# A change to a kernel

A Trainium2 kernel in raw Bass. Each change is traced through the code before it is run; then its result is given, and at the end why.

## The inputs

The reference program's inputs, by name, type and shape:

~~~text
L0_attn_x: float32 [1, 2048, 128]
L0_attn_Wq: float32 [128, 1024]
L0_attn_bq: float32 [1024]
L0_attn_Wk: float32 [128, 1024]
L0_attn_bk: float32 [1024]
L0_attn_Wv: float32 [128, 1024]
L0_attn_bv: float32 [1024]
L0_attn_Wo: float32 [1024, 128]
L0_attn_bo: float32 [128]
L0_ffn_gate_w: float32 [128, 8]
L0_ffn_w1: float32 [8, 128, 512]
L0_ffn_b1: float32 [8, 512]
L0_ffn_w2: float32 [8, 512, 128]
L0_ffn_b2: float32 [8, 128]
~~~

## The kernel

This version passes the check below. Parts that the changes do not touch are left out, as marked.

~~~python
import math
from contextlib import ExitStack
import numpy as np
import concourse.bass as bass
from concourse import mybir
ALU = mybir.AluOpType
ACT = mybir.ActivationFunctionType
AX = mybir.AxisListType
F32 = mybir.dt.float32
F32R = mybir.dt.float32r
U32 = mybir.dt.uint32
I32 = mybir.dt.int32
P = 128
T, D = 2048, 128
H, DH = 16, 64
HD = H * DH
E, F = 8, 512
EPS = 1e-5
DEN_MIN = 1e-6
NC = T // P
SC = 4
NS = NC // SC
ST = SC * P
NP = H // 2
VW = DH + 1
CS = 2 * VW
GH = 4
NG = H // GH
FB = F // P
QK_JOBS = 2 * NP
V_JOBS = 2 * SC
K_JOBS = 2 * SC
GROUPS = SC * NG
PH = 2 * GH
PAIRS = GROUPS // 2
V_AT = {2 * _m + 2: _m for _m in range(V_JOBS - 1)}
K_ORDER = ((0, 0), (1, 0), (2, 0), (0, 1), (1, 1), (2, 1), (3, 0), (3, 1))
K_AT = {6: 0, 8: 1, 10: 2, 11: 3, 12: 4, 14: 5, 15: 6}
COMB_AT, BIAS_AT, BIAS_AFTER = 7, 9, 4
OT_AT, WO_AT, YT_AT, GATE_AT = 3, 5, 11, 14
STATS_AFTER, NORM_AFTER, NORMED_AFTER, YLOW_AFTER, BEST_AFTER = 1, 2, 3, 5, 6
TB = P
UNITS = tuple((i, range(SC)) for i in range(NS - 1)) + ((NS - 1, range(2)), (NS - 1, range(2, SC)))
NU = len(UNITS)
def full_after(tokens):
    return -(-(2 * tokens - E * (TB - 1)) // TB)
TABLES = (2, 4)
FIRST = (0, full_after(T - SC * P))
NB = (2 * T + E * (TB - 1)) // TB
COUNT = (FIRST[1], NB - FIRST[1])
PITCH = 2 * T
PLACES = E * PITCH - T
ROW = D + 2
QC = E * T // TB
BR = T // P
SPREAD = ((0, 4), (4, 8))
ONE_Q, FULL_Q, START_Q, E_Q, AT_Q = 48, 56, 57, 58, 59
YR, ZR, WR, XR = 10, 8, 6, 4
def moe_block(nc, x, Wq, bq, Wk, bk, Wv, bv, Wo, bo, gate_w, w1, b1, w2, b2,
              c_rot, c_pair, c_ident, c_small, c_tri, c_ids, out, ybuf, zbuf):
    with ExitStack() as ctx:
        def sb(name, shape, dt=F32):
            return ctx.enter_context(nc.sbuf_tensor(name, shape, dt))
        def sem(name):
            return ctx.enter_context(nc.semaphore(name))
        ps = ctx.enter_context(nc.psum_tensor("ps", [P, 8, 512], F32))
        x_sb = sb("x_sb", [P, NC, D])
        wo_sb = sb("wo_sb", [P, NP, D])
        gate_sb = sb("gate_sb", [P, E])
        gate_hi = sb("gate_hi", [P, E], F32R)
        gate_lo = sb("gate_lo", [P, E], F32R)
        brows = sb("brows", [2 * NP, P])
        bcols = sb("bcols", [P, 2 * NP])
        b1q = sb("b1q", [QC, F])
        bv_all = sb("bv_all", [P, HD])
        bo_all = sb("bo_all", [P, D])
        b2_sb = sb("b2_sb", [P, D])
        rot = sb("rot", [P, 4, NC])
        pair = sb("pair", [P, SC, P])
        ident = sb("ident", [P, P])
        small = sb("small", [P, 64])
        iota = small[:, 0:E]
        tri = sb("tri", [P, 2, P], F32R)
        ids = sb("ids", [P, 2, NC], U32)
        blank = sb("blank", [P, BR, ROW])
        neg_half = sb("neg_half", [P, NC])
        mv = sb("mv", [P, NC, 2])
        st6 = sb("st6", [P, NC, 6])
        rstd = sb("rstd", [P, NC])
        veps = sb("veps", [P, NC])
        xh = sb("xh", [P, SC, D])
        xT_hi = sb("xT_hi", [P, ST], F32R)
        xT_lo = sb("xT_lo", [P, ST], F32R)
        cs4 = sb("cs4", [P, 4, SC])
        am = sb("am", [P, 2, 2, PH // 2, P])
        state = sb("state", [P, NP, CS])
        tcs = sb("tcs", [P, 2, H, VW])
        rden = sb("rden", [P, 2, H])
        dmax = sb("dmax", [P, 2, H])
        on = sb("on", [P, 2, H, DH])
        oT = sb("oT", [P, 2, NP, P])
        mv2 = sb("mv2", [P, SC, 2])
        st62 = sb("st62", [P, SC, 6])
        rstd2 = sb("rstd2", [P, SC])
        veps2 = sb("veps2", [P, SC])
        yr = sb("yr", [P, 2, SC, ROW])
        yT_hi = sb("yT_hi", [P, ST], F32R)
        yT_lo = sb("yT_lo", [P, ST], F32R)
        lg = sb("lg", [P, SC, E])
        top = sb("top", [P, SC, E])
        idx = sb("idx", [P, SC, E], U32)
        idxf = sb("idxf", [P, SC, 2])
        warm = sb("warm", [P, 1])
        holder = sb("holder", [P, 1])
        gap = sb("gap", [P, SC])
        th = sb("th", [P, SC])
        hot = sb("hot", [P, 2, SC, E])
        hotw = sb("hotw", [P, 2, SC, E])
        any2 = sb("any2", [P, SC, E], F32R)
        cnt = sb("cnt", [P, E])
        pos = sb("pos", [P, SC, E])
        sel = sb("sel", [P, 2, SC, E])
        slot = sb("slot", [P, 2, SC], U32)
        nq8 = sb("nq8", [QC, E])
        nq = sb("nq", [QC, 1])
        ex = [sb(f"ex{k}", [QC, 2], F32R) for k in range(len(TABLES))]
        free = sb("free", [QC, 2])
        early = sb("early", [QC, 2])
        match = sb("match", [QC, NB])
        b1t = sb("b1t", [P, FB, NB])
        tab = sb("tab", [1, 2, NB], I32)
        comb = sb("comb", [P, SC, E])
        combT = sb("combT", [P, SC, P])
        yb = [sb(f"yb{k}", [P, ROW]) for k in range(3)]
        w1b = [sb(f"w1b{k}", [P, F]) for k in range(2)]
        xb = sb("xb", [P, XR, P])
        acc = x_sb
        attn = ExitStack()
        def sb_attn(name, shape, dt=F32):
            return attn.enter_context(nc.sbuf_tensor(name, shape, dt))
        W = sb_attn("W", [P, 6, HD], F32R)
        w_hi = [W[:, 2 * k, :] for k in range(3)]
        w_lo = [W[:, 2 * k + 1, :] for k in range(3)]
        qT = sb_attn("qT", [P, NP, ST])
        kT = sb_attn("kT", [P, NP, ST])
        kn = sb_attn("kn", [P, SC, HD])
        w_in = [kn[:, k, :] for k in (3, 1, 2)]
        os = sb_attn("os", [P, 2, 2, 2 * CS])
        vb = os[:].rearrange("p a r n -> p (a r n)")[:, 0:HD].rearrange("p (a n) -> p a n", a=2)
        vcs = sb_attn("vcs", [P, SC, H, 2, VW])
        attn.close()
        w2_sb = sb("w2_sb", [P, E, F])
        w1b += [sb(f"w1b{k}", [P, F]) for k in range(2, WR)]
        zin = sb("zin", [P, 2, NC, D])
        hT = sb("hT", [P, 2, FB, P])
        yb += [sb(f"yb{k}", [P, ROW]) for k in range(3, YR)]
        z = sb("z", [P, ZR, D])
        x_in = [sem(f"x_in{k}") for k in range(NS)]
        pair_in = [sem(f"pair_in{c}") for c in range(SC)]
        wl_in = [sem(f"wl_in{k}") for k in range(3)]
        w1_in = [sem(f"w1_in{k}") for k in range(WR)]
        w2_in = sem("w2_in")
        b1_in = sem("b1_in")
        yb_in = [sem(f"yb_in{k}") for k in range(YR)]
        z_out = [sem(f"z_out{k}") for k in range(ZR)]
        zin_in = [sem(f"zin_in{k}") for k in range(NS)]
        tri_in = sem("tri_in")
        blank_out = sem("blank_out")
        y_out = [sem(f"y_out{k}") for k in range(NU)]
        brow_in = sem("brow_in")
        row_in = sem("row_in")
        c_in = sem("c_in")
        stored = sem("stored")
        memsets = sem("memsets")
        bT_ps = sem("bT_ps")
        bT_ok = sem("bT_ok")
        whi_ok = sem("whi_ok")
        wlo_ok = sem("wlo_ok")
        bn1_ok = sem("bn1_ok")
        mv1_ok = sem("mv1_ok")
        var1 = sem("var1")
        rstd1_ok = sem("rstd1_ok")
        xh_ok = sem("xh_ok")
        xT_ps = sem("xT_ps")
        xThi_ok = sem("xThi_ok")
        xTlo_ok = sem("xTlo_ok")
        big_ps = sem("big_ps")
        big_ok = sem("big_ok")
        v_ps = sem("v_ps")
        v_add = sem("v_add")
        v_rot = sem("v_rot")
        kn_ps = sem("kn_ps")
        kn_ok = sem("kn_ok")
        cs_ok = sem("cs_ok")
        vone = sem("vone")
        sc_ps = sem("sc_ps")
        am_ok = sem("am_ok")
        o_ps = sem("o_ps")
        os_ok = sem("os_ok")
        tcs_ok = sem("tcs_ok")
        st_ok = sem("st_ok")
        dmax_ok = sem("dmax_ok")
        rden_ok = sem("rden_ok")
        on_ok = sem("on_ok")
        oT_ps = sem("oT_ps")
        oT_ok = sem("oT_ok")
        wo_ps = sem("wo_ps")
        x2_open = sem("x2_open")
        x2_ok = sem("x2_ok")
        bn2_ok = sem("bn2_ok")
        mv2_ok = sem("mv2_ok")
        var2 = sem("var2")
        rstd2_ok = sem("rstd2_ok")
        yh_ok = sem("yh_ok")
        yT_ps = sem("yT_ps")
        yThi_ok = sem("yThi_ok")
        yTlo_ok = sem("yTlo_ok")
        lg_ps = sem("lg_ps")
        lg_ok = sem("lg_ok")
        top_ok = sem("top_ok")
        gap_ok = sem("gap_ok")
        th_ok = sem("th_ok")
        idx_ok = sem("idx_ok")
        idxf_ok = sem("idxf_ok")
        wts_ok = sem("wts_ok")
        hot_ok = sem("hot_ok")
        hotw_ok = sem("hotw_ok")
        any_ok = sem("any_ok")
        comb_ok = sem("comb_ok")
        cT_ps = sem("cT_ps")
        cT_ok = sem("cT_ok")
        b2_ps = sem("b2_ps")
        acc0_ok = sem("acc0_ok")
        tri_ok = sem("tri_ok")
        rows_ok = sem("rows_ok")
        rank_ps = sem("rank_ps")
        sel_ok = sem("sel_ok")
        pos_ok = sem("pos_ok")
        cnt_ok = sem("cnt_ok")
        slot_ok = sem("slot_ok")
        nq8_ok = sem("nq8_ok")
        nq_ok = sem("nq_ok")
        ex_ok = sem("ex_ok")
        early_ok = sem("early_ok")
        free_ok = sem("free_ok")
        pre_ps = sem("pre_ps")
        match_ok = sem("match_ok")
        tab_ps = sem("tab_ps")
        tab_ok = sem("tab_ok")
        xb_ps = sem("xb_ps")
        xb_ok = sem("xb_ok")
        h_ps = sem("h_ps")
        h_ok = sem("h_ok")
# ... lines 254 to 283 left out
            def pair_in_next(i, c):
                sp.wait_ge(am_ok, i * PAIRS + (c + 1) * 2)
                sp.dma_start(pair[:, c, :], c_pair[:, (i + 1) * SC + c, :]).then_inc(pair_in[c], 16)
            def blank_next(e):
                sp.dma_start(ybuf[e * PITCH:e * PITCH + T, :].rearrange("(p s) w -> p (s w)", p=P),
                             blank[:].rearrange("p s w -> p (s w)")).then_inc(blank_out, 16)
# ... lines 290 to 311 left out
            def load_block(b):
                if b >= YR:
                    sp.wait_ge(z_out[(b - YR) % ZR], 16 * ((b - YR) // ZR + 1))
                at = sp.value_load(tab[0:1, 1, b:b + 1], min_val=0, max_val=PLACES)
                sp.dma_start(yb[b % YR][:], ybuf[bass.ds(at, TB), :]).then_inc(yb_in[b % YR], 16)
                if b >= WR:
                    sp.wait_ge(h_ps, 2 * (b - WR) + 2)
                sp.dma_start(w1b[b % WR][:], w1[bass.ds(at // PITCH, 1), :, :].rearrange("e p n -> p (e n)")
                             ).then_inc(w1_in[b % WR], 16)
            def unit_landed(u):
                sp.wait_ge(y_out[u], 16 * 2 * len(UNITS[u][1]))
# ... lines 323 to 344 left out
        def _(pool):
# ... lines 346 to 349 left out
            def first_root(k):
                pool.wait_ge(var1, k + 1)
                pool.tensor_tensor(rstd[:, k * SC:(k + 1) * SC], veps[:, k * SC:(k + 1) * SC],
                                   neg_half[:, 0:SC], ALU.pow).then_inc(rstd1_ok, 1)
# ... lines 354 to 360 left out
            def normalise(i, c):
                pool.wait_ge(rden_ok, i * SC + c + 1)
                if c >= 2:
                    pool.wait_ge(oT_ps, i * 2 * SC + 2 * (c - 1))
                pool.tensor_tensor(on[:, c % 2, :, :], tcs[:, c % 2, :, 0:DH],
                                   rden[:, c % 2, :, None].broadcast_to([P, H, DH]), ALU.mult
                                   ).then_inc(on_ok, 1)
            def open_residual(i):
                pool.wait_ge(xh_ok, (i + 1) * SC)
                tile = x_sb[:, i * SC:(i + 1) * SC, :]
                pool.tensor_tensor(tile, tile, bo_all[:, None, :].broadcast_to([P, SC, D]), ALU.add).then_inc(x2_open, 1)
            def root(u):
                n = len(UNITS[u][1])
                pool.wait_ge(var2, u + 1)
                pool.tensor_tensor(rstd2[:, 0:n], veps2[:, 0:n], neg_half[:, 0:n], ALU.pow).then_inc(rstd2_ok, 1)
            def second_rows(u):
                i, cs = UNITS[u]
                here = slice(cs[0], cs[-1] + 1)
                if 1 <= u <= NS - 1:
                    pool.wait_ge(y_out[u - 1], 16 * 2 * SC)
                pool.tensor_copy(yr[:, :, here, D].bitcast(U32), ids[:, :, i * SC + cs[0]:i * SC + cs[-1] + 1])
                pool.wait_ge(yh_ok, u + 1)
                pool.tensor_copy(yr[:, 1, here, 0:D], yr[:, 0, here, 0:D]).then_inc(rows_ok, 1)
            def rows_out(u, m):
                cs = UNITS[u][1]
                if m == 0:
                    pool.wait_ge(rows_ok, u + 1)
                    pool.wait_ge(slot_ok, u + 1)
                    pool.wait_ge(wts_ok, u + 1)
                    if u == 0:
                        pool.wait_ge(blank_out, 16 * (E + 1))
                k, c = m // len(cs), cs[m % len(cs)]
                pool.indirect_dma_start(ybuf, bass.IndirectOffsetOnAxis(ap=slot[:, k, c:c + 1], axis=0),
                                        yr[:, k, c, :], None).then_inc(y_out[u], 16)
            def attention(i):
                if i >= 1:
                    root(i - 1)
                    second_rows(i - 1)
                for c in range(SC):
                    if i >= 1 and c < 2:
                        pool.wait_ge(oT_ps, (i - 1) * 2 * SC + 2 * (c + SC - 1))
                    if i == 0 and c == 1:
                        pool.wait_ge(tri_ok, 1)
                    if c == 0:
                        if i == 0:
                            pool.wait_ge(c_in, 16 * 4)
                        open_residual(i)
                    normalise(i, c)
                    if i == NS - 1 and c == 2:
                        root(NS - 1)
                    if i >= 1 and c < len(SPREAD):
                        for m in range(*SPREAD[c]):
                            rows_out(i - 1, m)
            def results_out(b):
                pool.wait_ge(z_ok, b + 1)
                pool.indirect_dma_start(zbuf, bass.IndirectOffsetOnAxis(ap=yb[b % YR][:, D:D + 1].bitcast(U32), axis=0),
                                        z[:, b % ZR, :], None, bounds_check=2 * T - 1, oob_is_err=False).then_inc(z_out[b % ZR], 16)
# ... lines 418 to 447 left out
            def turn_out(i, c):
                for half in range(2):
                    act.wait_ge(oT_ps, i * 2 * SC + 2 * c + half + 1)
                    act.activation(oT[:, c % 2, half * 4:half * 4 + 4, :],
                                   ps[:, 6 + half, :].rearrange("p (a b) -> p a b", b=P), ACT.Copy
                                   ).then_inc(oT_ok, 1)
            def front(i, tail):
                def keys(m):
                    act.wait_ge(kn_ps, i * K_JOBS + m + 1)
                    c, half = K_ORDER[m]
                    act.activation(kn[:, c, half * 512:half * 512 + 512], ps[:, 5, :], ACT.Copy).then_inc(kn_ok, 1)
                for j in range(QK_JOBS):
                    if j in K_AT:
                        keys(K_AT[j])
                    dst = (kT if j < NP else qT)[:, j % NP, :]
                    col = (NP if j < NP else 0) + j % NP
                    act.wait_ge(big_ps, i * QK_JOBS + j + 1)
                    act.activation(dst, ps[:, j % 4, :], ACT.Relu, bias=bcols[:, col:col + 1]).then_inc(big_ok, 1)
                    if tail and j == OT_AT:
                        turn_out(i - 1, SC - 1)
                    if tail and j == YT_AT:
                        y_turned(i - 1, 6)
                    if i >= 2 and j == COMB_AT:
                        comb_turned(i - 2)
                keys(K_JOBS - 1)
            def y_turned(u, bank):
                n = len(UNITS[u][1]) * P
                act.wait_ge(yT_ps, u + 1)
                act.activation(yT_hi[:, 0:n], ps[:, bank, 0:n], ACT.Copy).then_inc(yThi_ok, 1)
            def share(u):
                cs = UNITS[u][1]
                act.wait_ge(gap_ok, u + 1)
                act.activation(th[:, cs[0]:cs[-1] + 1], gap[:, cs[0]:cs[-1] + 1], ACT.Tanh, scale=0.5).then_inc(th_ok, 1)
            def x_turned(i):
                act.wait_ge(xT_ps, i + 1)
                act.activation(xT_hi[:], ps[:, 6, :], ACT.Copy).then_inc(xThi_ok, 1)
            def comb_turned(i):
                act.wait_ge(cT_ps, i + 1)
                if i >= 1:
                    act.wait_ge(b2_ps, i)
                act.wait_ge(memsets, 4)
                act.activation(combT[0:E, :, :], ps[0:E, 7, :].rearrange("p (a b) -> p a b", b=P), ACT.Copy).then_inc(cT_ok, 1)
            def out_sums(i, n):
                act.wait_ge(o_ps, i * GROUPS + n + 1)
                if n == 0:
                    act.wait_ge(v_rot, i * V_JOBS + V_JOBS)
                if n >= 2:
                    act.wait_ge(tcs_ok, i * GROUPS + n - 1)
                act.activation(os[:, n % 2, :, 0:CS], ps[:, 2 + 2 * (n % 2):4 + 2 * (n % 2), CS:2 * CS],
                               ACT.Copy).then_inc(os_ok, 1)
            def attention(i, tail):
                for n in range(GROUPS - 2):
                    c, g = n // NG, n % NG
                    if g == 2 and c >= 1:
                        turn_out(i, c - 1)
                    out_sums(i, n)
                    if tail and n == 1:
                        share(i - 1)
                    if i == 0 and n == 1:
                        act.wait_ge(tri_in, 16 * 2)
                        act.activation(tri[:].rearrange("p s (h d) -> p (s h) d", d=DH), on[:, 1, 0:4, :], ACT.Copy
                                       ).then_inc(tri_ok, 1)
                    if n == GROUPS - 5 and i + 1 < NS:
                        x_turned(i + 1)
                turn_out(i, SC - 2)
            def last_pair(i):
                out_sums(i, GROUPS - 2)
                out_sums(i, GROUPS - 1)
# ... lines 516 to 521 left out
            def hidden(b):
                if b == 0:
                    act.wait_ge(tab_ok, 1)
                if b == FIRST[1]:
                    act.wait_ge(tab_ok, 2)
                if b >= 2:
                    act.wait_ge(z_ps, b - 1)
                for f in range(FB):
                    if f % 2 == 0:
                        act.wait_ge(h_ps, b * 2 + f // 2 + 1)
                    act.activation(hT[:, b % 2, f, :], ps[:, b % 2 * 2 + f // 2, f % 2 * P:f % 2 * P + P], ACT.Gelu,
                                   bias=b1t[:, f, b:b + 1]).then_inc(h_ok, 1)
# ... lines 534 to 559 left out
        def _(dve):
            def norm1_stats(k):
                dve.wait_ge(x_in[k], 16)
                for c in range(k * SC, (k + 1) * SC):
                    last = dve.bn_stats(st6[:, c, :], x_sb[:, c, :])
                last.then_inc(bn1_ok, 1)
                dve.wait_ge(bn1_ok, k + 1)
                for c in range(k * SC, (k + 1) * SC):
                    last = dve.bn_aggr(mv[:, c, :], st6[:, c, :])
                last.then_inc(mv1_ok, 1)
                dve.wait_ge(mv1_ok, k + 1)
                dve.tensor_scalar(veps[:, k * SC:(k + 1) * SC], mv[:, k * SC:(k + 1) * SC, 1], EPS, None, ALU.add
                                  ).then_inc(var1, 1)
            def normed(i):
                for c in range(SC):
                    dve.tensor_scalar(xh[:, c, :], x_sb[:, i * SC + c, :],
                                      mv[:, i * SC + c, 0:1], rstd[:, i * SC + c:i * SC + c + 1],
                                      ALU.subtract, ALU.mult).then_inc(xh_ok, 1)
            def low_half(k, count):
                dve.wait_ge(whi_ok, count)
                dve.tensor_tensor(w_lo[k][:], w_in[k], f32(w_hi[k][:]), ALU.subtract).then_inc(wlo_ok, 1)
            def angles(i):
                dve.tensor_copy(cs4[:], rot[:, :, i * SC:(i + 1) * SC]).then_inc(cs_ok, 1)
            def x_low(i):
                dve.wait_ge(xThi_ok, i + 1)
                dve.tensor_tensor(xT_lo[:], ps[:, 6, :], f32(xT_hi[:]), ALU.subtract).then_inc(xTlo_ok, 1)
            def ones_columns(i):
                dve.wait_ge(cs_ok, i + 1)
                for c in range(SC):
                    for s in range(2):
                        last = dve.tensor_copy(vcs[:, c, :, s, DH], cs4[:, s, c:c + 1].broadcast_to([P, H]))
                last.then_inc(vone, 1)
# ... lines 592 to 605 left out
            def front(i, tail):
                angles(i)
                ones_columns(i)
                for m in range(V_JOBS):
                    if m == V_JOBS - 1:
                        if not tail:
                            dve.wait_ge(c_in, 16 * 4)
                        masked(i, 0)
                    if not tail and 4 <= m < NS + 3:
                        norm1_stats(m - 3)
                    values(i, m, tail)
                    if not tail and m == 0:
                        low_half(0, 3)
                        dve.wait_ge(whi_ok, 4)
                        dve.tensor_tensor(gate_lo[:], gate_sb[:], f32(gate_hi[:]), ALU.subtract).then_inc(wlo_ok, 1)
                    if tail and m == STATS_AFTER:
                        norm2_stats(i - 1)
                    if tail and m == NORM_AFTER:
                        norm2(i - 1)
                    if tail and m == NORMED_AFTER:
                        normed2(i - 1)
                    if i >= 2 and m == BIAS_AFTER:
                        open_sum(i - 2)
                    if tail and m == YLOW_AFTER:
                        y_low(i - 1)
                    if tail and m == BEST_AFTER:
                        best_two(i - 1)
            def masked(i, p):
                c = p // 2
                if p % 2 == 0:
                    dve.wait_ge(pair_in[c], i * 16 + 16)
                dve.wait_ge(sc_ps, i * PAIRS + p + 1)
                if p >= 2:
                    dve.wait_ge(o_ps, i * GROUPS + 2 * p - 2)
                dve.tensor_tensor(am[:, p % 2, :, :, :],
                                  ps[:, 0:2, :].rearrange("p r (q t) -> p r q t", t=P),
                                  pair[:, c, None, None, :].broadcast_to([P, 2, PH // 2, P]), ALU.mult).then_inc(am_ok, 1)
            def taken(i, n, opening=False):
                c, g = n // NG, n % NG
                if g == 0 and c >= 2:
                    dve.wait_ge(on_ok, i * SC + c - 1)
                dve.wait_ge(os_ok, i * GROUPS + n + 1)
                ob = ps[:, 2 + 2 * (n % 2):4 + 2 * (n % 2), 0:CS]
                dve.tensor_tensor(state[:, 2 * g:2 * g + 2, :], ps[:, 2 + 2 * (n % 2):4 + 2 * (n % 2), 2 * CS:3 * CS],
                                  state[:, 2 * g:2 * g + 2, :], ALU.add).then_inc(st_ok, 1)
                taker = tcs[:, c % 2, g * GH:(g + 1) * GH, :].rearrange("p (r b) v -> p r (b v)", r=2)
                if opening:
                    dve.tensor_copy(taker, ob).then_inc(tcs_ok, 1)
                else:
                    dve.scalar_tensor_tensor(out=taker, in0=os[:, n % 2, :, 0:CS], scalar=cs4[:, 2, c:c + 1],
                                             in1=ob, op0=ALU.mult, op1=ALU.add).then_inc(tcs_ok, 1)
                if g == NG - 1:
                    dve.wait_ge(tcs_ok, i * GROUPS + n + 1)
                    dve.tensor_scalar(dmax[:, c % 2, :], tcs[:, c % 2, :, DH], cs4[:, 3, c:c + 1], None, ALU.max
                                      ).then_inc(dmax_ok, 1)
                    dve.wait_ge(dmax_ok, i * SC + c + 1)
                    dve.reciprocal(rden[:, c % 2, :], dmax[:, c % 2, :]).then_inc(rden_ok, 1)
            def residual(i, c, count=1):
                dve.wait_ge(wo_ps, i * SC + c + count)
                tile = acc[:, i * SC + c:i * SC + c + count, :]
                dve.tensor_tensor(tile, ps[:, 7, 0:count * D].rearrange("p (c d) -> p c d", d=D), tile, ALU.add
                                  ).then_inc(x2_ok, count)
            def norm2_stats(u):
                i, cs = UNITS[u]
                if cs[-1] == SC - 1:
                    residual(i, SC - 1)
                dve.wait_ge(x2_ok, i * SC + cs[-1] + 1)
                dve.memset(holder[:], 0.0)
                for m, c in enumerate(cs):
                    last = dve.bn_stats(st62[:, m, :], acc[:, i * SC + c, :])
                last.then_inc(bn2_ok, 1)
            def norm2(u):
                n = len(UNITS[u][1])
                dve.wait_ge(bn2_ok, u + 1)
                dve.memset(holder[:], 0.0)
                for m in range(n):
                    last = dve.bn_aggr(mv2[:, m, :], st62[:, m, :])
                last.then_inc(mv2_ok, 1)
                dve.wait_ge(mv2_ok, u + 1)
                dve.tensor_scalar(veps2[:, 0:n], mv2[:, 0:n, 1], EPS, None, ALU.add).then_inc(var2, 1)
            def normed2(u):
                i, cs = UNITS[u]
                dve.wait_ge(rstd2_ok, u + 1)
                if 1 <= u <= NS - 1:
                    dve.wait_ge(y_out[u - 1], 16 * 2 * SC)
                for m, c in enumerate(cs):
                    last = dve.tensor_scalar(yr[:, 0, c, 0:D], acc[:, i * SC + c, :], mv2[:, m, 0:1], rstd2[:, m:m + 1],
                                             ALU.subtract, ALU.mult)
                last.then_inc(yh_ok, 1)
            def y_low(u, bank=6):
                n = len(UNITS[u][1]) * P
                dve.wait_ge(yThi_ok, u + 1)
                dve.tensor_tensor(yT_lo[:, 0:n], ps[:, bank, 0:n], f32(yT_hi[:, 0:n]), ALU.subtract).then_inc(yTlo_ok, 1)
            def best_two(u, bank=7):
                cs = UNITS[u][1]
                n, here = len(cs), slice(cs[0], cs[-1] + 1)
                dve.wait_ge(lg_ps, u + 1)
                dve.tensor_copy(lg[:, here, :], ps[:, bank, 0:n * E].rearrange("p (c e) -> p c e", e=E)).then_inc(lg_ok, 1)
                dve.wait_ge(lg_ok, u + 1)
                dve.memset(holder[:], 0.0)
                for c in cs:
                    last = dve.max(top[:, c, :], lg[:, c, :])
                last.then_inc(top_ok, 1)
                dve.wait_ge(top_ok, u + 1)
                dve.tensor_tensor(gap[:, here], top[:, here, 0], top[:, here, 1], ALU.subtract).then_inc(gap_ok, 1)
                for c in cs:
                    last = dve.max_index(idx[:, c, :], top[:, c, :], lg[:, c, :])
                last.then_inc(idx_ok, 1)
                dve.wait_ge(idx_ok, u + 1)
                dve.tensor_copy(idxf[:, here, :], idx[:, here, 0:2]).then_inc(idxf_ok, 1)
                each = [P, 2, n, E]
                dve.wait_ge(idxf_ok, u + 1)
                if u >= 1:
                    dve.wait_ge(rank_ps, u)
                dve.tensor_tensor(hot[:, :, here, :], iota[:, None, None, :].broadcast_to(each),
                                  idxf[:, here, :].rearrange("p c k -> p k c")[:, :, :, None].broadcast_to(each),
                                  ALU.is_equal).then_inc(hot_ok, 1)
                dve.wait_ge(hot_ok, u + 1)
                dve.tensor_tensor(any2[:, here, :], hot[:, 0, here, :], hot[:, 1, here, :], ALU.add).then_inc(any_ok, 1)
            def shares(u):
                cs = UNITS[u][1]
                here = slice(cs[0], cs[-1] + 1)
                wts = yr[:, :, here, D + 1]
                dve.wait_ge(th_ok, u + 1)
                dve.tensor_scalar(wts[:, 0, :], th[:, here], 0.5, 0.5, ALU.mult, ALU.add)
                dve.tensor_scalar(wts[:, 1, :], th[:, here], -0.5, 0.5, ALU.mult, ALU.add).then_inc(wts_ok, 1)
            def combine(i):
                dve.wait_ge(wts_ok, i + 1 if i < NS - 1 else NU)
                if i >= 1:
                    dve.wait_ge(cT_ps, i)
                dve.tensor_tensor(hotw[:], hot[:], yr[:, :, :, D + 1][:, :, :, None].broadcast_to([P, 2, SC, E]), ALU.mult
                                  ).then_inc(hotw_ok, 1)
                dve.wait_ge(hotw_ok, i + 1)
                dve.tensor_tensor(comb[:], hotw[:, 0, :, :], hotw[:, 1, :, :], ALU.add).then_inc(comb_ok, 1)
            def places(u, bank=6):
                cs = UNITS[u][1]
                n, here = len(cs), slice(cs[0], cs[-1] + 1)
                dve.wait_ge(rank_ps, u + 1)
                dve.wait_ge(cnt_ok, u + 1)
                dve.tensor_tensor(pos[:, here, :], ps[:, bank, 0:n * E].rearrange("p (c e) -> p c e", e=E),
                                  cnt[:, None, :].broadcast_to([P, n, E]), ALU.add).then_inc(pos_ok, 1)
                dve.wait_ge(pos_ok, u + 1)
                dve.tensor_tensor(cnt[:], ps[:, bank, n * E:n * E + E], cnt[:], ALU.add).then_inc(cnt_ok, 1)
                dve.tensor_tensor(sel[:, :, here, :], hot[:, :, here, :],
                                  pos[:, None, here, :].broadcast_to([P, 2, n, E]), ALU.mult).then_inc(sel_ok, 1)
                dve.wait_ge(sel_ok, u + 1)
                if 1 <= u <= NS - 1:
                    dve.wait_ge(y_out[u - 1], 16 * 2 * SC)
                with nc.allow_low_precision(reason="whole numbers below 2**24"):
                    dve.tensor_reduce(slot[:, :, here], sel[:, :, here, :], AX.X, ALU.add).then_inc(slot_ok, 1)
            def full_blocks(t):
                last = t == len(TABLES) - 1
                dve.wait_ge(cnt_ok, TABLES[t] + 2)
                dve.tensor_tensor(nq8[:], cnt[0:QC, :], small[0:QC, ONE_Q:ONE_Q + E], ALU.mult).then_inc(nq8_ok, 1)
                dve.wait_ge(nq8_ok, t + 1)
                dve.tensor_reduce(nq[:], nq8[:], AX.X, ALU.add).then_inc(nq_ok, 1)
                dve.wait_ge(nq_ok, t + 1)
                dve.wait_ge(free_ok, t + 1)
                at = START_Q if last else FULL_Q
                dve.scalar_tensor_tensor(out=ex[t][:], in0=nq[:].broadcast_to([QC, 2]), scalar=small[0:QC, at:at + 1],
                                         in1=free[:], op0=ALU.is_gt if last else ALU.is_ge, op1=ALU.mult
                                         ).then_inc(ex_ok, 1)
            def match_blocks(t, bank=7):
                n = COUNT[t]
                dve.wait_ge(pre_ps, t + 1)
                if t < len(TABLES) - 1:
                    dve.scalar_tensor_tensor(out=early[:], in0=ps[0:QC, bank, 256:258], scalar=float(n), in1=f32(ex[t][:]),
                                             op0=ALU.is_lt, op1=ALU.mult).then_inc(early_ok, 1)
                    dve.wait_ge(early_ok, t + 1)
                    dve.tensor_tensor(free[:], free[:], early[:], ALU.subtract).then_inc(free_ok, 1)
                dve.scalar_tensor_tensor(out=match[:, 0:n], in0=small[0:QC, 0:n], scalar=ps[0:QC, bank, 256:257],
                                         in1=f32(ex[t][:, 0:1]).broadcast_to([QC, n]),
                                         op0=ALU.is_equal, op1=ALU.mult).then_inc(match_ok, 1)
            def table(t, bank=7):
                n, at = COUNT[t], FIRST[t]
                dve.wait_ge(tab_ps, t + 1)
                dve.tensor_copy(b1t[:, :, at:at + n], ps[:, bank, 352:352 + FB * n].rearrange("p (b n) -> p b n", n=n))
                dve.tensor_copy(tab[:, 0, at:at + n], ps[0:1, bank, 256:256 + n])
                dve.tensor_scalar(tab[:, 1, at:at + n], ps[0:1, bank, 288:288 + n], float(PLACES), None, ALU.add
                                  ).then_inc(tab_ok, 1)
            def open_sum(i, bank=7):
                dve.wait_ge(b2_ps, i + 1)
                tile = acc[:, i * SC:(i + 1) * SC, :]
                dve.tensor_tensor(tile, ps[:, bank, :].rearrange("p (c d) -> p c d", d=D), tile, ALU.add
                                  ).then_inc(acc0_ok, 1)
            def finish(i):
                taken(i, GROUPS - 2)
                taken(i, GROUPS - 1)
                residual(i, SC - 2)
            def attention(i, tail):
                for p in range(1, PAIRS):
                    masked(i, p)
                    if p % 2 == 1 and p > 4:
                        if p == 5:
                            dve.wait_ge(x2_open, i + 1)
                        residual(i, p // 2 - 2)
                    if tail and p == 1:
                        places(i - 1)
                    if i == NS - 1 and p == 5:
                        match_blocks(0)
                    if i == NS - 1 and p == 6:
                        table(0)
                    if i == NS - 1 and p == PAIRS - 1:
                        norm2_stats(i)
                        norm2(i)
                    for n in (2 * p - 2, 2 * p - 1):
                        taken(i, n, opening=not tail and n < NG)
                        if i == NS - 1 and n == GROUPS - 4:
                            normed2(i)
                    if tail and p == 1:
                        shares(i - 1)
                        combine(i - 1)
                    if i == NS - 1 and p == 2:
                        full_blocks(0)
                    if p == 4 and i + 1 < NS:
                        if not tail:
                            dve.wait_ge(rstd1_ok, NS)
                        normed(i + 1)
                    if p == 6 and i + 1 < NS:
                        x_low(i + 1)
            norm1_stats(0)
            dve.wait_ge(rstd1_ok, 1)
            normed(0)
            low_half(1, 1)
            x_low(0)
            low_half(2, 2)
            dve.wait_ge(row_in, 16 * 3)
            front(0, False)
            dve.wait_ge(memsets, 4)
            attention(0, False)
            for i in range(1, NS):
                finish(i - 1)
                if i == 1:
                    dve.tensor_copy(cnt[:], small[:, 40:48]).then_inc(cnt_ok, 1)
                    dve.memset(free[:], 1.0).then_inc(free_ok, 1)
                front(i, True)
                attention(i, True)
            def first_rows():
                dve.wait_ge(xT_ps, NS + 1)
                dve.tensor_copy(xb[:, 0:2, :], ps[:, 6, 0:2 * P].rearrange("p (b r) -> p b r", b=2)).then_inc(xb_ok, 2)
            def block_rows(b):
                dve.wait_ge(xb_ps, b - 1)
                dve.tensor_copy(xb[:, b % XR, :], ps[:, 5, b % 2 * P:b % 2 * P + P]).then_inc(xb_ok, 1)
            def weighed(b):
                dve.wait_ge(z_ps, b + 1)
                if b >= ZR:
                    dve.wait_ge(z_out[b % ZR], 16 * (b // ZR))
                dve.tensor_scalar(z[:, b % ZR, :], ps[:, 4, 0:D], yb[b % YR][:, D + 1:D + 2], None, ALU.mult
                                  ).then_inc(z_ok, 1)
            def add_results(k):
                dve.wait_ge(zin_in[k], 32)
                tile = acc[:, k * SC:(k + 1) * SC, :]
                dve.tensor_tensor(tile, tile, zin[:, 0, k * SC:(k + 1) * SC, :], ALU.add).then_inc(sum_ok, 1)
                dve.wait_ge(sum_ok, k + 1)
                dve.tensor_tensor(tile, tile, zin[:, 1, k * SC:(k + 1) * SC, :], ALU.add).then_inc(out_ok, 1)
            first_rows()
            y_low(NS - 1, 7)
            taken(NS - 1, GROUPS - 2)
            taken(NS - 1, GROUPS - 1)
            residual(NS - 1, SC - 2)
            best_two(NS - 1, 5)
            block_rows(2)
            norm2_stats(NS)
            norm2(NS)
            places(NS - 1)
            shares(NS - 1)
            weighed(0)
            normed2(NS)
            block_rows(3)
            weighed(1)
            block_rows(4)
            y_low(NS, 7)
            weighed(2)
            block_rows(5)
            best_two(NS, 7)
            weighed(3)
            block_rows(6)
            weighed(4)
            places(NS, 7)
            shares(NS)
            full_blocks(1)
            block_rows(7)
            weighed(5)
            match_blocks(1, 6)
            block_rows(8)
            weighed(6)
            block_rows(9)
            weighed(7)
            table(1, 6)
            block_rows(10)
            weighed(8)
            for b in range(9, NB):
                if b + 2 < NB:
                    block_rows(b + 2)
                weighed(b)
                if b == 10:
                    open_sum(NS - 2)
                    combine(NS - 1)
                if b == 12:
                    open_sum(NS - 1)
            dve.wait_ge(acc0_ok, NS)
            for k in range(NS):
                add_results(k)
        @block.tensor
        def _(pe):
            mm = pe.matmul
            def split3(o, a, b, part_a, part_b):
                mm(o, part_a(a[0]), part_b(b[0]), start=True, stop=False)
                mm(o, part_a(a[0]), part_b(b[1]), start=False, stop=False)
                return mm(o, part_a(a[1]), part_b(b[0]), start=False, stop=True)
            def turn_x(i):
                for c in range(SC):
                    pe.wait_ge(xh_ok, i * SC + c + 1)
                    last = pe.transpose(ps[:, 6, c * P:(c + 1) * P], xh[:, c, :], ident[:])
                last.then_inc(xT_ps, 1)
            def front(i, tail):
                pe.wait_ge(xThi_ok, i + 1)
                pe.wait_ge(xTlo_ok, i + 1)
                def block(j):
                    if j >= 4:
                        pe.wait_ge(big_ok, i * QK_JOBS + j - 3)
                    if not tail and j == NP:
                        pe.wait_ge(whi_ok, 3)
                        pe.wait_ge(wlo_ok, 3)
                    w, b = 1 if j < NP else 0, j % NP
                    split3(ps[:, j % 4, :], (w_hi[w], w_lo[w]), (xT_hi, xT_lo),
                           lambda t: t[:, b * P:(b + 1) * P], lambda t: t[:]).then_inc(big_ps, 1)
                def values(m):
                    if m >= 1:
                        pe.wait_ge(v_add, i * V_JOBS + m)
                    if not tail and m == 0:
                        pe.wait_ge(whi_ok, 2)
                        pe.wait_ge(wlo_ok, 2)
                    c, half = m // 2, m % 2
                    split3(ps[:, 4, :], (xT_hi, xT_lo), (w_hi[2], w_lo[2]),
                           lambda t: t[:, c * P:(c + 1) * P], lambda t: t[:, half * 512:half * 512 + 512]
                           ).then_inc(v_ps, 1)
                def keys(m):
                    c, half = K_ORDER[m]
                    if m == 0:
                        pe.wait_ge(big_ok, i * QK_JOBS + NP // 2)
                    elif half == 1:
                        pe.wait_ge(big_ok, i * QK_JOBS + NP)
                    if m >= 1:
                        pe.wait_ge(kn_ok, i * K_JOBS + m)
                    for q in range(4):
                        last = pe.transpose(ps[:, 5, q * P:(q + 1) * P], kT[:, half * 4 + q, c * P:(c + 1) * P], ident[:])
                    last.then_inc(kn_ps, 1)
                for j in range(QK_JOBS):
                    if tail and j == 2:
                        pe.wait_ge(tcs_ok, i * GROUPS)
                    if j in K_AT:
                        keys(K_AT[j])
                    block(j)
                    if j in V_AT:
                        values(V_AT[j])
                    if tail and j == OT_AT:
                        turn_out(i - 1, SC - 1)
                    if tail and j == WO_AT:
                        project(i - 1, SC - 1)
                    if tail and j == YT_AT:
                        turn_y(i - 1)
                    if i >= 2 and j == COMB_AT:
                        pe.wait_ge(x2_ok, i * SC)
                        turn_comb(i - 2)
                    if i >= 2 and j == BIAS_AT:
                        biases(i - 2)
                    if tail and j == GATE_AT:
                        if i >= 2:
                            pe.wait_ge(acc0_ok, i - 1)
                        gate(i - 1)
                scores(i, 0)
                values(V_JOBS - 1)
                keys(K_JOBS - 1)
                if tail:
                    ranks(i - 1)
            def scores(i, p):
                if p == 0:
                    pe.wait_ge(big_ok, i * QK_JOBS + QK_JOBS - 2)
                c = p // 2
                if p == 1:
                    pe.wait_ge(big_ok, i * QK_JOBS + QK_JOBS)
                if p >= 1:
                    pe.wait_ge(am_ok, i * PAIRS + p)
                for b in range(PH // 2):
                    for r in range(2):
                        rows, of = slice(64 * r, 64 * r + 64), p % 2 * (PH // 2) + b
                        last = mm(ps[:, r, b * P:(b + 1) * P], kT[rows, of, c * P:(c + 1) * P],
                                  qT[rows, of, c * P:(c + 1) * P], start=True, stop=True)
                last.then_inc(sc_ps, 1)
            def before(i, n):
                c, g = n // NG, n % NG
                if n == 1:
                    pe.wait_ge(v_add, i * V_JOBS + V_JOBS)
                    pe.wait_ge(kn_ok, i * K_JOBS + K_JOBS)
                if n >= 2:
                    pe.wait_ge(tcs_ok, i * GROUPS + n - 1)
                if c >= 1:
                    pe.wait_ge(st_ok, i * GROUPS + n - NG + 1)
                for q in range(2):
                    for r in range(2):
                        rows = slice(64 * r, 64 * r + 64)
                        mm(ps[:, 2 + 2 * (n % 2) + r, 0:2 * CS].rearrange("p (s b v) -> p b s v", s=2, b=2)[:, q, :, :],
                           qT[rows, 2 * g + q, c * P:(c + 1) * P],
                           state[rows, 2 * g + q, :].rearrange("p (s v) -> p s v", s=2),
                           start=(q == 0), stop=False, skip_group_check=True)
            def within(i, n, opening):
                c, g = n // NG, n % NG
                pe.wait_ge(am_ok, i * PAIRS + n // 2 + 1)
                if opening and n == 1:
                    pe.wait_ge(v_add, i * V_JOBS + V_JOBS)
                    pe.wait_ge(kn_ok, i * K_JOBS + K_JOBS)
                if opening and n >= 2:
                    pe.wait_ge(tcs_ok, i * GROUPS + n - 1)
                if g == 0:
                    pe.wait_ge(v_rot, i * V_JOBS + 2 * c + 2)
                    pe.wait_ge(kn_ok, i * K_JOBS + 2 * c + 2)
                    pe.wait_ge(vone, i + 1)
                for q in range(2):
                    for r in range(2):
                        for t in (64, 0):
                            mm(ps[t:t + 64, 2 + 2 * (n % 2) + r, q * VW:q * VW + VW],
                               am[:, n // 2 % 2, r, (2 * g + q) % (PH // 2), t:t + 64],
                               vcs[:, c, g * GH + 2 * r + q, 0, :],
                               start=(opening and q == 0), stop=True, skip_group_check=True)
                for q in range(2):
                    for r in (1, 0):
                        last = mm(ps[64 * r:64 * r + 64, 2 + 2 * (n % 2) + q, 2 * CS:3 * CS],
                                  kn[:, c, (2 * g + q) * P + r * DH:(2 * g + q) * P + (r + 1) * DH],
                                  vcs[:, c, g * GH + 2 * r + q, :, :].rearrange("p s v -> p (s v)"),
                                  start=True, stop=True, skip_group_check=True)
                last.then_inc(o_ps, 1)
            def outputs(i, p, opening=False):
                for n in (2 * p, 2 * p + 1):
                    if not opening:
                        before(i, n)
                for n in (2 * p, 2 * p + 1):
                    within(i, n, opening)
            def turn_out(i, c):
                pe.wait_ge(on_ok, i * SC + c + 1)
                for half in range(2):
                    if half == 1 and c >= 1:
                        pe.wait_ge(x2_ok, i * SC + c)
                    for q in range(4):
                        pr = half * 4 + q
                        last = pe.transpose(ps[:, 6 + half, q * P:(q + 1) * P],
                                            on[:, c % 2, 2 * pr:2 * pr + 2, :].rearrange("p h d -> p (h d)"),
                                            ident[:])
                    last.then_inc(oT_ps, 1)
            def project(i, c):
                pe.wait_ge(oT_ok, i * 2 * SC + 2 * c + 2)
                for pr in range(NP):
                    last = mm(ps[:, 7, 0:D], oT[:, c % 2, pr, :], wo_sb[:, pr, :], start=(pr == 0), stop=(pr == NP - 1))
                last.then_inc(wo_ps, 1)
            def turn_y(u, bank=6):
                pe.wait_ge(yh_ok, u + 1)
                for m, c in enumerate(UNITS[u][1]):
                    last = pe.transpose(ps[:, bank, m * P:(m + 1) * P], yr[:, 0, c, 0:D], ident[:])
                last.then_inc(yT_ps, 1)
            def gate(u, bank=7):
                pe.wait_ge(yThi_ok, u + 1)
                pe.wait_ge(yTlo_ok, u + 1)
                for c in range(len(UNITS[u][1])):
                    last = split3(ps[:, bank, c * E:(c + 1) * E], (yT_hi, yT_lo), (gate_hi, gate_lo),
                                  lambda t: t[:, c * P:(c + 1) * P], lambda t: t[:])
                last.then_inc(lg_ps, 1)
            def turn_comb(i):
                pe.wait_ge(comb_ok, i + 1)
                for c in range(SC):
                    last = pe.transpose(ps[0:E, 7, c * P:(c + 1) * P], comb[:, c, :], ident[:])
                last.then_inc(cT_ps, 1)
            def biases(i):
                pe.wait_ge(cT_ok, i + 1)
                for c in range(SC):
                    last = mm(ps[:, 7, c * D:(c + 1) * D], combT[:, c, :], b2_sb[:], start=True, stop=True)
                last.then_inc(b2_ps, 1)
            def ranks(u, bank=6):
                cs = UNITS[u][1]
                n = len(cs)
                pe.wait_ge(any_ok, u + 1)
                pe.wait_ge(tri_ok, 1)
                mm(ps[:, bank, 0:n * E], tri[:, 0, :], any2[:, cs[0]:cs[-1] + 1, :].rearrange("p c e -> p (c e)"),
                   start=True, stop=False, skip_group_check=True)
                for m in range(n):
                    last = mm(ps[:, bank, (m + 1) * E:(n + 1) * E].rearrange("p (c e) -> p c e", e=E), tri[:, 1, :],
                              any2[:, cs[m], None, :].broadcast_to([P, n - m, E]), start=False, stop=True,
                              skip_group_check=True)
                last.then_inc(rank_ps, 1)
            def blocks_before(t, bank=7):
                pe.wait_ge(ex_ok, t + 1)
                mm(ps[0:QC, bank, 256:258], tri[0:QC, 0, 0:QC], ex[t][:], start=True, stop=True,
                   skip_group_check=True).then_inc(pre_ps, 1)
            def block_table(t, bank=7):
                n = COUNT[t]
                pe.wait_ge(match_ok, t + 1)
                pe.wait_ge(b1_in, 16 * E)
                for f in range(FB):
                    mm(ps[:, bank, 352 + f * n:352 + (f + 1) * n], b1q[:, f * P:(f + 1) * P], match[:, 0:n],
                       start=True, stop=True, skip_group_check=True)
                mm(ps[0:1, bank, 256:256 + n], small[0:QC, E_Q:E_Q + 1], match[:, 0:n], start=True, stop=True,
                   skip_group_check=True)
                mm(ps[0:1, bank, 288:288 + n], small[0:QC, AT_Q:AT_Q + 1], match[:, 0:n], start=True, stop=True,
                   skip_group_check=True).then_inc(tab_ps, 1)
            def first_rows():
                for b in range(2):
                    pe.wait_ge(yb_in[b], 16)
                    last = pe.transpose(ps[:, 6, b * P:b * P + P], yb[b][:, 0:D], ident[:])
                last.then_inc(xT_ps, 1)
            def attention(i, tail):
                for p in range(1, PAIRS + 1):
                    if p < PAIRS:
                        scores(i, p)
                    if i == NS - 1 and p == 6:
                        pe.wait_ge(oT_ok, i * 2 * SC + 4)
                        block_table(0)
                    if i == NS - 1 and p == PAIRS:
                        pe.wait_ge(oT_ok, i * 2 * SC + 2 * (SC - 2) + 1)
                        first_rows()
                        pe.wait_ge(oT_ok, i * 2 * SC + 2 * (SC - 1))
                        turn_y(i, 7)
                    outputs(i, p - 1, opening=not tail and p <= 2)
                    if p % 2 == 1 and p >= 3:
                        if p == 3 and tail:
                            pe.wait_ge(cnt_ok, i + 1)
                        if p == 5 and i == NS - 1:
                            pe.wait_ge(match_ok, 1)
                        if p == PAIRS - 1 and i + 1 < NS:
                            pe.wait_ge(xThi_ok, i + 2)
                            pe.wait_ge(xTlo_ok, i + 2)
                        turn_out(i, p // 2 - 1)
                    if p % 2 == 0 and p >= 4:
                        if i == NS - 1 and p == 4:
                            pe.wait_ge(oT_ok, i * 2 * SC + 2)
                            blocks_before(0)
                        if i == NS - 1 and p == 6:
                            pe.wait_ge(tab_ok, 1)
                        if i == NS - 1 and p == PAIRS:
                            pe.wait_ge(yTlo_ok, NS)
                        project(i, p // 2 - 2)
                    if p == PAIRS - 2 and i + 1 < NS:
                        pe.wait_ge(oT_ok, i * 2 * SC + 3)
                        turn_x(i + 1)
# ... lines 1148 to 1159 left out
            def block_rows(b):
                pe.wait_ge(yb_in[b % YR], 16 * (b // YR) + 16)
                if b == 2:
                    pe.wait_ge(tcs_ok, NS * GROUPS)
                    pe.wait_ge(st_ok, NS * GROUPS)
                    pe.wait_ge(lg_ok, NS)
                if b >= 3:
                    pe.wait_ge(xb_ok, b)
                pe.transpose(ps[:, 5, b % 2 * P:b % 2 * P + P], yb[b % YR][:, 0:D], ident[:]).then_inc(xb_ps, 1)
# ... lines 1169 to 1183 left out
            def down(b):
                which = pe.value_load(tab[0:1, 0, b:b + 1], min_val=0, max_val=E - 1)
                if b == 0:
                    pe.wait_ge(w2_in, 16 * E)
                if b >= 1:
                    pe.wait_ge(z_ok, b)
                for f in range(FB):
                    if f % 2 == 0:
                        pe.wait_ge(h_ok, b * FB + f + 2)
                    w = w2_sb[:, bass.ds(which, 1), f * D:(f + 1) * D].rearrange("p e n -> p (e n)")
                    last = mm(ps[:, 4, 0:D], hT[:, b % 2, f, :], w, start=(f == 0), stop=(f == FB - 1))
                last.then_inc(z_ps, 1)
            def step(b):
                if b + 2 < NB:
                    block_rows(b + 2)
                if b + 1 < NB:
                    hidden(b + 1)
                down(b)
# ... lines 1202 to 1238 left out
_INS = ["L0_attn_x", "L0_attn_Wq", "L0_attn_bq", "L0_attn_Wk", "L0_attn_bk", "L0_attn_Wv", "L0_attn_bv",
# ... lines 1240 to 1264 left out
def heads_in_blocks(a):
    parts = a.reshape(-1, NG, 2, 2, DH).transpose(0, 1, 3, 2, 4)
    return np.ascontiguousarray(parts).reshape(a.shape)
def kernel(**inputs):
# ... lines 1269 to 1275 left out
    args = [nc.dram_tensor(n, a.shape, mybir.dt.from_np(a.dtype), kind="ExternalInput").ap()
            for n, a in arrays.items()]
    out = nc.dram_tensor("out", (1, T, D), F32, kind="ExternalOutput").ap()
    ybuf = nc.dram_tensor("ybuf", (PLACES + TB, ROW), F32).ap()
    zbuf = nc.dram_tensor("zbuf", (2 * T, D), F32).ap()
# ... lines 1281 to 1284 left out
~~~

## The check

Each version is built for the chip and then run in the instruction-level simulator with its race detector on. The run must end, and the outputs must be finite and agree with the reference within bounds. A version can fail by a data race, a semaphore race, a deadlock, NaN or inf, wrong values, a read of memory that it has not written, or a refusal by the build. The simulator fills memory that was never written with NaN and refuses most reads of bytes that still belong to an earlier tile.

## Change 1, to the kernel above

~~~diff
--- before.py
+++ after.py
@@ -50,7 +50,7 @@
 COUNT = (FIRST[1], NB - FIRST[1])
 PITCH = 2 * T
 PLACES = E * PITCH - T
-ROW = D + 2
+ROW = D + 16
 QC = E * T // TB
 BR = T // P
 SPREAD = ((0, 4), (4, 8))
~~~

### Trace

1. One hunk: `ROW = D + 2` becomes `ROW = D + 16`, 130 to 144 fp32 words, 520 to 576 bytes a row. It touches `blank` [P, BR, ROW], `yr` [P, 2, SC, ROW], `yb0`..`yb9` [P, ROW], and DRAM `ybuf` (PLACES + TB, ROW). No semaphore, PSUM bank or loop count uses ROW.

2. SBUF space, bytes per partition. Growth before the attention region: `blank` 16×14×4 = 896, `yr` 8×56 = 448, three `yb` 168, together 1512. After it: seven `yb`, 392.
Persistent tiles at ROW = 144, with QC = 128, NB = 39:
- x_sb 8192, wo_sb 4096, gates 96, brows 512, bcols 64, b1q 2048, bv_all 4096, bo_all 512, b2_sb 512, rot 256, pair 2048, ident 512, small 256, tri 1024, ids 128: 24352.
- blank 9216, neg_half 64, mv 128, st6 384, rstd 64, veps 64, xh 2048, xT_hi and xT_lo 4096, cs4 64, am 8192, state 4160, tcs 8320, rden and dmax 256, on 8192, oT 8192: 53440.
- mv2 to veps2 160, yr 4608, yT 4096, lg to th 472, hot to slot 1088, nq8 to early 68, match 156, b1t 624, tab 312, comb 128, combT 2048, yb 1728, w1b 4096, xb 2048: 21632.
Sum 99424. Attention region: W 24576, qT, kT, kn 16384 each, os 4160, vcs 33280: 111168. Peak 210592. The Trainium skill's page "SBUF — State Buffer" gives about 208 KiB usable. The margin is about 2,200 bytes; rounding every small tile to 32 bytes would take a few hundred of them. The tiles after `attn.close()` total 16384 + 8192 + 16384 + 4096 + 4032 + 4096 = 53184, well under 111168. The build has room.

3. Who writes `yr`? `normed2` writes `yr[:, 0, c, 0:D]`. `second_rows` writes `yr[:, :, here, D]` from `ids` and `yr[:, 1, here, 0:D]`. `shares` writes `wts = yr[:, :, here, D + 1]`. Together these cover columns 0..129 on both planes. At ROW = 130 that was the whole row; at 144 columns 130..143 have no writer in the printed lines.

4. Who reads `yr` whole? `rows_out`: `pool.indirect_dma_start(ybuf, ..., yr[:, k, c, :], None)`. First trip u = 0, m = 0 (in pool `attention(1)`, c = 0): k = 0, c = 0, source `yr[:, 0, 0, 0:144]`. A middle trip, u = 1, m = 5, reads `yr[:, 1, 1, :]`. The last unit has cs = 2..3, and m = 3 reads `yr[:, 1, 3, :]`. Every trip carries 14 words per partition that no printed line wrote.

5. Could an opening memset cover them? The pool's first lines (346 to 349) are left out; `wait_ge(memsets, 4)` shows at least four increments, with targets not printed. The passing version wrote each `yr` column explicitly, and the diff adds no clearing instruction. On the printed lines those columns stay never written.

6. What does the simulator do with that read? Memory never written is filled with NaN, and a read is refused for bytes that still belong to an earlier tile. `yr` is allocated before `attn = ExitStack()`, so it does not lie over the released attention tiles and has no earlier owner. The DMA therefore copies NaN-filled padding into `ybuf` columns 130..143. The check still lists a read of memory not written as a failure, so this access carries the risk.

7. Does the padding reach arithmetic? `load_block` copies `ybuf[bass.ds(at, TB), :]` whole into `yb[b % YR]`, for b = 0 slot 0, b = 20 slot 0, b = 38 slot 8. Printed readers take `[:, 0:D]` (`first_rows`, `block_rows`), `[:, D:D + 1]` (`results_out`) and `[:, D + 1:D + 2]` (`weighed`). `turn_y` takes `yr[:, 0, c, 0:D]` and `combine` column D + 1. No compute operand touches column 130 or beyond, so the NaN moves by DMA only and never enters `acc`.

8. `yb3`..`yb9` lie over old attention bytes, at shifted addresses. The load writes all 576 bytes before any read, gated by `yb_in`. The waits ordering those loads after the region's last use are partly left out and the diff does not alter them.

9. `blank_next`: `(p s) w -> p (s w)` gives 16×144 words on both sides. The writer of `blank` is left out. Offsets `at` and `slot` count rows, so PITCH and PLACES hold; row starts of 576 bytes stay 4-byte aligned. `kernel` sizes `ybuf` from ROW.

10. Weighing: space fits, no ordering changed, and outputs use only columns 0..129. The riskiest new access is `yr[:, k, c, :]` in `rows_out`, which reads 14 unwritten columns on every schedule. Its effect on values is closed by the `0:D`, `D:D + 1` and `D + 1:D + 2` slices on `yb`. Its legality is closed by no line: the scatter at u = 0, m = 0 reads memory the kernel has not written, a named failure. The forecast is a failure there, with a pass next and a space refusal last.

Verdict before the run: it reads memory that it has not written, or goes out of bounds (chance of passing: 40 in 100).

### Result

The version read memory that it had not written, or went out of bounds.

~~~text
RuntimeError: Attempt to read data for sbuf tensor yr (id: 44) accessed memory that's partially uninitialized
~~~

## Trying a fix

Step 10 found it: the message's tensor `yr` is the source `yr[:, k, c, :]` in `rows_out`, partially uninitialized in columns 130..143. A repair can write those 14 words on both planes before `rows_ok`; `second_rows(0)` can do so, on the Pool queue itself.

~~~diff
--- before.py
+++ after.py
@@ -379,4 +379,6 @@
                 if 1 <= u <= NS - 1:
                     pool.wait_ge(y_out[u - 1], 16 * 2 * SC)
+                if u == 0:
+                    pool.memset(yr[:, :, :, D + 2:ROW], 0.0)
                 pool.tensor_copy(yr[:, :, here, D].bitcast(U32), ids[:, :, i * SC + cs[0]:i * SC + cs[-1] + 1])
                 pool.wait_ge(yh_ok, u + 1)
~~~

The memset precedes the copy that raises `rows_ok`, and every `rows_out` follows that count, so all 144 words are written for every unit; nothing overwrites the padding later. Its bytes are disjoint from those DVE writes. No tile or count changes. The run passed the `blank_out` wait before this read, so `blank` is likely whole. What remains is a left-out line with a fixed 130-word row, which is unlikely. Chance of passing: 90 in 100.

The patched version passed the check.

The run confirms that the padding of `yr` was the fault and the check found no second one behind it; the patched version was not run on a chip. The patch cures the unwritten read and adds no wait. It costs one Pool memset of 112 words a partition, and the wider row is kept. A memset in `normed2(0)` ahead of `yh_ok` should also serve; it was not run. The writer of `blank` is among the left-out lines, so that `blank` is whole rests on the runs and not on printed code.

## Why change 1 failed

The rule comes from the message and the check: the simulator refuses a DMA source in SBUF that is partly uninitialized. At `ROW = D + 2` the same whole-row scatter was safe because `normed2`, `second_rows` and `shares` filled the row exactly. The printed readers of `yb` stop at column 129, so a chip would only carry stale padding through `ybuf` (not run on a chip; the left-out lines are not covered).

The trace in hindsight. The forecast was right. Steps 3 and 4 decided it: the writers end short of what `rows_out` reads. Statements in steps 6 and 2 are false. Step 6's "The DMA therefore copies NaN-filled padding into `ybuf`" did not happen: the read was refused, which settles that step's doubt and makes its hedge too weak. Step 7's "so the NaN moves by DMA only" is false for the same reason: in the simulator the NaN moves nowhere. Its list of the printed readers holds. Step 5 rested on left-out pool lines; the result shows that they do not clear the padding. Step 2 miscounts `lg` to `th`: those tiles take 456 bytes, not 472, so the persistent sum is 99408, the peak 99408 + 111168 = 210576 and the margin about 2,250. Its conclusion holds, since the build accepted the space. Steps 8 and 9 rested on left-out lines; the patched version keeps those accesses unchanged and passes.

To carry over. When a row width is padded, list the columns that each writer covers and compare them with every whole-row read, DMA sources included. The simulator refuses a partly unwritten source even where no compute uses the padding.
